# A change to a kernel

A Trainium2 kernel in raw Bass. Each change is traced through the code before it is run; then its result is given, and at the end why.

## The inputs

The reference program's inputs, by name, type and shape:

~~~text
x: float32 [4, 256, 256]
fside_BxSxS_0: float32 [4, 256, 256]
cond_512: float32 [4, 64]
L0_cond_w: float32 [256]
L0_cond_u: float32 [256]
L0_attn_W: float32 [256, 256]
L0_attn_g1: float32 [16]
L0_attn_g2: float32 [16]
L0_attn_g3: float32 [16]
L0_cond2_w: float32 [256]
L0_cond2_u: float32 [256]
L0_ffn_weight: bfloat16 [256, 256]
L0_ffn_bias: bfloat16 [256]
L1_cond_w: float32 [256]
L1_cond_u: float32 [256]
L1_attn_w_q: float32 [256, 256]
L1_attn_w_k: float32 [256, 256]
L1_attn_w_v: float32 [256, 256]
L1_attn_w_o: float32 [256, 256]
L1_cond2_w: float32 [256]
L1_cond2_u: float32 [256]
L1_ffn_w1: float32 [1024, 256]
L1_ffn_w2: float32 [256, 1024]
~~~

## The kernel

This version passes the check below. Parts that the changes do not touch are left out, as marked.

~~~python
from contextlib import ExitStack
import numpy as np
import concourse.bass as bass
from concourse import mybir
ALU = mybir.AluOpType
ACT = mybir.ActivationFunctionType
AX = mybir.AxisListType.X
F32 = mybir.dt.float32
BF16 = mybir.dt.bfloat16
F16 = mybir.dt.float16
UP = 1024.0
FP8 = mybir.dt.float8e4
P = 128
B, T, C = 4, 256, 256
HALF = C // P
TT = T // P
SEG = HALF * T
N = B * SEG
H, D = 16, 16
SLOT = 32
CH = 4
PAIRS = H // 2
# ... lines 23 to 27 left out
EPS_Q8 = 1e-6
# ... lines 29 to 33 left out
STEPS = [
    "cond_sum", "cond_tanh", "decay_exp", "ek_raw", "ekv_done", "decay_ready", "decay_edge", "prep_done",
    "pool_chain", "dve_chain", "act_chain", "pads_set",
    "m_done", "mv_done", "scan_done", "den_early", "num_early", "mid_added0", "mid_added1", "mid_added2", "back_added0", "back_added1",
    "back_added2", "ln_done", "rec_done", "gate_ready",
    "tanh_done", "a_done", "x_done",
    "proj0_done", "sq0_done", "ss0_done", "rs0_done", "k0_done", "v0_done", "ktr0_done", "kT0_done", "qT0_done",
# ... lines 41 to 47 stand in the diff
    "xqtr_done", "xqT_done", "hid_done", "relu_done", "rowscale_done", "sqr_done", "hq_done", "hqtr_done",
    "hqT_done", "ffn1_done", "res_done", "stored0", "stored1",
]
def build(nc, xT_d, kT_d, vec_d, cond_d, gains_d, gcol_d, attn0_d, ffn0_d, bias0_d, attn1_d, w1_d, w2_d,
          ident_d, rope_d, out_d):
    ctx = ExitStack()
    with ctx:
        def sb(name, shape, dt=F32):
            return ctx.enter_context(nc.sbuf_tensor(name, shape, dt))
        S = {n: ctx.enter_context(nc.semaphore(n)) for n in LOADS + STEPS}
        xT = sb("xT", [P, N])
        kT = sb("kT", [P, N])
        sg = sb("sg", [P, N])
# ... lines 61 to 63 left out
        G = [sb(f"G{l}", [P, N]) for l in range(LAYERS)]
# ... lines 65 to 79 left out
        ident = sb("ident", [P, P])
        identb = sb("identb", [P, P], BF16)
# ... lines 82 to 92 left out
        w8 = sb("w8", [P, HALF, C], BF16)
        w8q = sb("w8q", [P, HALF, C], FP8)
        bias8 = sb("bias8", [P, HALF], BF16)
        rope = sb("rope", [P, TT, 2, D])
        kp = sb("kp", [P, 2, 2 * TT * H, SLOT])
# ... lines 98 to 108 left out
        rs = sb("rs", [P, TT * H])
        pm = cond[:, 2, 0:B]
        sc8 = cond[:, 2, 8:16]
# ... lines 112 to 123 left out
        rot1 = [G[1][:, i * SEG:(i + 1) * SEG].rearrange("p (h d) -> p h d", d=D) for i in range(2)]
        rot2 = [G[1][:, (2 + i) * SEG:(3 + i) * SEG].rearrange("p (h d) -> p h d", d=D) for i in range(2)]
# ... lines 126 to 143 left out
        PM = ctx.enter_context(nc.psum_tensor("PM", [P, 2, 512], F32))
        PO = ctx.enter_context(nc.psum_tensor("PO", [P, 2, 512], F32))
        def seg(b, lo=0, n=SEG):
            return slice(b * SEG + lo, b * SEG + lo + n)
        def wkv_at(n):
# ... lines 149 to 155 stand in the diff
            return [n for at, n in WKV1.items() if at + lag == p]
        def exps(slots):
            return (slots + 1) // 2 + slots // 2 * 2 * TT
        def added(n):
            return 16 * len([m for m in range(EARLY, n + 1) if m % RING == n % RING])
        def vt_col(buf, row):
            return vt[:, buf, row, :]
# ... lines 163 to 174 stand in the diff
        @block.sync
        def _(sp):
            for b in range(B):
                sp.dma_start(kT[:, seg(b)], kT_d[:, seg(b)]).then_inc(S[f"ld_k{b}"], 16)
# ... lines 179 to 181 left out
            for b in range(B):
                sp.dma_start(xT[:, seg(b)], xT_d[:, seg(b)]).then_inc(S[f"ld_x{b}"], 16)
            sp.dma_start(w0[:], attn0_d).then_inc(S["ld_attn0"], 16)
            sp.dma_start(ident[:], ident_d).then_inc(S["ld_ident"], 16)
            sp.dma_start(gains[:], gains_d.partition_broadcast(P)).then_inc(S["ld_gains"], 16)
            sp.dma_start(gcol[:], gcol_d).then_inc(S["ld_gcol"], 16)
            sp.dma_start(w8[:], ffn0_d).then_inc(S["ld_ffn0"], 16)
            sp.dma_start(bias8[:], bias0_d).then_inc(S["ld_ffn0"], 16)
            sp.dma_start(rope[:], rope_d).then_inc(S["ld_rope"], 16)
            sp.wait_ge(S["a_done"], B)
# ... lines 192 to 202 left out
        def _(pool):
            count = [0]
            def link(ins):
                count[0] += 1
                ins.then_inc(S["pool_chain"], 1)
                pool.wait_ge(S["pool_chain"], count[0])
            def wkv(n):
                l, b, r = wkv_at(n)
                pool.wait_ge(S["mv_done"], n + 1)
                pool.wait_ge(S["scan_done"], 4 * n + 2)
                nc.gpsimd.dma_start(fwd[:, r], mid[:, r], accum_op=ALU.add).then_inc(S[f"mid_added{r}"], 16)
                pool.wait_ge(S[f"mid_added{r}"], added(n))
                pool.wait_ge(S["scan_done"], 4 * n + 4)
                nc.gpsimd.dma_start(fwd[:, r], bwd[:, r], accum_op=ALU.add).then_inc(S[f"back_added{r}"], 16)
            def v_rows(b):
# ... lines 218 to 220 left out
                nc.gpsimd.tensor_tensor(vt[:, b % 2, :, 0:D], kp[:, b % 2, 0:TT * H, 0:D],
                                        gains[:, 2, None, :].broadcast_to([P, TT * H, D]),
                                        ALU.mult).then_inc(S["v0_done"], 1)
# ... lines 224 to 228 left out
            nc.gpsimd.tensor_scalar(fb[:], cth[:], 0.05, 0.45, ALU.mult, ALU.add).then_inc(S["decay_ready"], 1)
            link(nc.gpsimd.tensor_scalar(dtf[:], cth[:], 0.25, 0.75, ALU.mult, ALU.add))
            pool.wait_ge(S["decay_exp"], 2)
            for l in range(LAYERS):
                nc.gpsimd.tensor_tensor(dec[:, l], dw[:, l, None, :].broadcast_to([P, B, HALF]),
                                        dtf[:, :, None].broadcast_to([P, B, HALF]),
                                        ALU.mult).then_inc(S["decay_ready"], 1)
            nc.gpsimd.memset(kp[:, 0], 0.0).then_inc(S["pads_set"], 1)
            nc.gpsimd.memset(kp[:, 1], 0.0).then_inc(S["pads_set"], 1)
# ... lines 238 to 240 left out
            for p in range(B * PAIRS):
                if p % PAIRS == 4 and p // PAIRS + 1 < B:
                    v_rows(p // PAIRS + 1)
                for n in steps0(p, 0):
                    wkv(n)
# ... lines 246 to 248 left out
            kq, kk = slice(0, TT * H), slice(TT * H, 2 * TT * H)
            pool.wait_ge(S["pv0_done"], B * CH)
            nc.gpsimd.memset(vt[:, :, :, D:2 * D], 1.0).then_inc(S["v_ones"], 1)
            link(nc.gpsimd.memset(kp[:, 0, kk, :], 0.0))
            link(nc.gpsimd.memset(kp[:, :, kk, D:D + 1], 1.0))
            link(nc.gpsimd.memset(kp[:, :, :, D + 1:D + 1 + TT], 0.0))
            for u in range(TT):
# ... lines 256 to 276 stand in the diff
            def tanh(s, b):
                if s == 0:
                    act.wait_ge(S[f"ld_x{b}"], 16)
                else:
                    act.wait_ge(S["x_done"], B * (s - 1) + b + 1)
                if s == 1:
                    act.wait_ge(S["proj0_done"], b + 1)
                if s == 2:
                    act.wait_ge(S["xq8_done"], b + 1)
                if s == 3:
                    act.wait_ge(S["vproj_done"], b + 1)
                nc.scalar.activation(sg[:, seg(b)], xT[:, seg(b)], ACT.Tanh, scale=0.5).then_inc(S["tanh_done"], 1)
            def prepare(n):
                l, b, r = wkv_at(n)
                if RING <= n < RING + EARLY:
                    act.wait_ge(S["den_early"], n - RING + 1)
                elif n >= RING + EARLY:
                    act.wait_ge(S[f"mid_added{r}"], added(n - RING))
                for h in range(HALF):
                    nc.scalar.activation(mid[:, r, 0, h * T:(h + 1) * T], kT[:, seg(b, h * T, T)], ACT.Exp,
# ... lines 297 to 301 left out
                nc.scalar.activation(DT[n % 2][:, 0:SEG].rearrange("p (h t) -> p h t", t=T)[:, :, 1:T],
                                     dec[:, l, b, :, None].broadcast_to([P, HALF, T - 1]),
                                     ACT.Copy).then_inc(S["prep_done"], 1)
            def wkv(n):
                l, b, r = wkv_at(n)
                if n < EARLY:
                    act.wait_ge(S["den_early"], n + 1)
                else:
                    act.wait_ge(S[f"back_added{r}"], added(n))
                nc.scalar.activation(fwd[:, r, 0], fwd[:, r, 0], ACT.Ln, bias=lnmin[:]).then_inc(S["ln_done"], 1)
                act.wait_ge(S["ln_done"], n + 1)
                nc.scalar.activation(fwd[:, r, 0], fwd[:, r, 0], ACT.Exp, scale=-1.0).then_inc(S["rec_done"], 1)
            for b in range(B):
                act.wait_ge(S[f"ld_k{b}"], 16)
                nc.scalar.activation(ek[:, seg(b)], kT[:, seg(b)], ACT.Exp).then_inc(S["ek_raw"], 1)
# ... lines 317 to 332 left out
            def rms(b):
# ... lines 334 to 337 left out
                nc.scalar.activation(sq, PM[:, 0, :], ACT.Square).then_inc(S["sq0_done"], 1)
# ... lines 339 to 345 left out
            def kT_copy(b):
                act.wait_ge(S["ktr0_done"], b + 1)
                if b >= 2:
                    act.wait_ge(S["qk0_done"], PAIRS * (b - 1))
                rows = PM[:].rearrange("p k (c t) -> p (k c) t", t=T)
                nc.scalar.activation(khigh[b % 2], rows, ACT.Copy).then_inc(S["kT0_done"], 1)
                nc.scalar.activation(qhigh[b % 2], rows, ACT.Copy, scale=gq[:]).then_inc(S["kT0_done"], 1)
            def yT_copy(b, turned, used, done):
# ... lines 354 to 356 left out
                nc.scalar.activation(yT[:], PM[:, 1, :].rearrange("p (h t) -> p h t", h=HALF),
                                     ACT.Copy).then_inc(S[done], 1)
            def rows_copy(q, ready, used, done):
# ... lines 360 to 362 left out
                nc.scalar.activation(yc[:, q % 2], PO[:, q % 2, 0:T], ACT.Copy).then_inc(S[done], 1)
            rms(0)
            wkv(1)
            act.wait_ge(S["gains_done"], 1)
            kT_copy(0)
            for p in range(SLOTS0):
                b, j = divmod(p, PAIRS)
                for n in steps0(p, 6):
                    wkv(n)
                for n in steps0(p, -1):
                    prepare(n)
                if p < B * PAIRS:
# ... lines 375 to 390 left out
                    rows_copy(p // 2 - 2, "pv0_done", "turned0_done", "rows0_done")
                if j == 2 and b + 1 < B:
                    rms(b + 1)
                if j == 5 and b + 1 < B:
# ... lines 395 to 407 stand in the diff
                act.wait_ge(S["wscale_done"], 1)
                w = (w1f, w2f)[n]
                nc.scalar.activation(w, w, ACT.Copy, scale=wsc[:, 4 + n:5 + n],
                                     bias=ROUND).then_inc(S["wround_done"], 1)
            def hqT_copy(t):
# ... lines 413 to 415 left out
                nc.scalar.activation(hqT[t % 2], PO[:, 0, :].bitcast(BF16), ACT.Copy,
# ... lines 417 to 422 left out
            def x3_copy(b):
                act.wait_ge(S["tok_done"], b + 1)
                nc.scalar.activation(x3tok[b], PM[:, 1, :].rearrange("p (u c) -> p u c", u=TT),
                                     ACT.Copy).then_inc(S["x3_done"], 1)
            for p in SLOTS1:
                b, j = p // PAIRS, p % PAIRS
                for t in ffn1_tiles(p, 4):
                    hqT_copy(t)
                for n in steps1(p, 6):
                    wkv(n)
# ... lines 433 to 435 left out
                if j == 0 and 2 <= b <= B + 1:
                    tanh(3, b - 2)
# ... lines 438 to 441 left out
                if 0 <= p < B * PAIRS:
                    if p >= 4:
                        act.wait_ge(S["pv1_done"], (p - 4) // 2 + 1)
                    for i in range(2):
                        act.wait_ge(S["s1_done"], 2 * p + i + 1)
                        nc.scalar.activation(E[:, p % 4, i, 0:384], PS[:, i, 0:384], ACT.Exp,
# ... lines 448 to 455 stand in the diff
                    if bb >= 3:
                        act.wait_ge(S["pv1_done"], CH * (bb - 2))
                    nc.scalar.activation(vt[:, bb % 3, :, 0:D], PM[:, 0, :].rearrange("p (h d) -> p h d", d=D),
# ... lines 459 to 473 stand in the diff
                    if bb >= 2:
                        act.wait_ge(S["mx_mm_done"], PAIRS * (bb - 1))
                    nc.scalar.activation(kTb[bb % 2], PM[:].rearrange("p k (c t) -> p (k c) t", t=T),
                                         ACT.Copy).then_inc(S["kTb_done"], 1)
                    nc.scalar.activation(kT1[bb % 3][:], PM[:].rearrange("p k (c t) -> p (k c) t", t=T),
                                         ACT.Copy).then_inc(S["kT1_done"], 1)
                if j == 5 and 0 <= b + 1 < B:
                    bb = b + 1
                    act.wait_ge(S["qre_done"], bb + 1)
                    if bb >= 2:
                        act.wait_ge(S["s1_done"], 2 * PAIRS * (bb - 1))
                    nc.scalar.activation(qT1[bb % 2][:, :, :], PM[:].rearrange("p k (c t) -> p (k c) t", t=T),
# ... lines 486 to 489 left out
        def _(dve):
            count = [0]
            def link(ins):
                count[0] += 1
                ins.then_inc(S["dve_chain"], 1)
                dve.wait_ge(S["dve_chain"], count[0])
            def gate(n):
                l, b, r = wkv_at(n)
                dve.wait_ge(S["rec_done"], n + 1)
                if n < EARLY:
                    dve.wait_ge(S["num_early"], n + 1)
                nc.vector.scalar_tensor_tensor(G[l][:, seg(b)], fwd[:, r, 0], 1e8, fwd[:, r, 1], ALU.min,
                                               ALU.mult).then_inc(S["gate_ready"], 1)
            def inputs(n):
                l, b, r = wkv_at(n)
                if l == 0:
                    dve.wait_ge(S["ek_raw"], b + 1)
                    dve.wait_ge(S["decay_ready"], 1)
                    link(nc.vector.tensor_scalar(vf[:, seg(b)], kT[:, seg(b)], fb[:, b:b + 1], None, ALU.mult))
                    link(nc.vector.tensor_scalar(ek[:, seg(b)], ek[:, seg(b)], EXP30, None, ALU.min))
                    nc.vector.tensor_tensor(ekv[:, seg(b)], ek[:, seg(b)], vf[:, seg(b)],
                                            ALU.mult).then_inc(S["ekv_done"], 1)
                dve.wait_ge(S["prep_done"], 3 * (n + 1))
                nc.vector.scalar_tensor_tensor(mid[:, r, 0], mid[:, r, 0], EXP30, ek[:, seg(b)], ALU.min,
                                               ALU.subtract).then_inc(S["m_done"], 1)
                dve.wait_ge(S["m_done"], n + 1)
                nc.vector.tensor_tensor(mid[:, r, 1], mid[:, r, 0], vf[:, seg(b)], ALU.mult).then_inc(S["mv_done"], 1)
                if n >= RING:
                    dve.wait_ge(S["gate_ready"], n + 1 - RING)
                dve.wait_ge(S["ekv_done"], b + 1)
            def ahead(n, i):
                l, b, r = wkv_at(n)
                src = (ek, ekv)[i]
                nc.vector.tensor_tensor_scan(fwd[:, r, i], DT[n % 2][:, 0:SEG], src[:, seg(b)], 0.0, ALU.mult,
                                             ALU.add).then_inc(S["scan_done"], 1)
            def behind(n, i):
                l, b, r = wkv_at(n)
                src = (ek, ekv)[i]
                nc.vector.tensor_tensor_scan(bwd[:, r, i][:, ::-1], DT[n % 2][:, 1:SEG + 1][:, ::-1],
                                             src[:, seg(b)][:, ::-1], 0.0, ALU.mult,
                                             ALU.add).then_inc(S["scan_done"], 1)
            def summed(n, i, done):
# ... lines 532 to 535 left out
                nc.vector.tensor_tensor(fwd[:, r, i], fwd[:, r, i], mid[:, r, i], ALU.add).then_inc(S[done], 1)
            def wkv(steps, p):
                for n in steps(p, 0):
                    inputs(n)
                for n in steps(p, 1):
                    for i in range(2):
                        ahead(n, i)
                for n in steps(p, 2):
                    for i in range(2):
                        behind(n, i)
            def gated(s, b):
                dve.wait_ge(S["tanh_done"], B * s + b + 1)
                dve.wait_ge(S["gate_ready"], B * s + b + 1)
                nc.vector.scalar_tensor_tensor(sg[:, seg(b)], sg[:, seg(b)], 1.0, G[s][:, seg(b)], ALU.add,
                                               ALU.mult).then_inc(S["a_done"], 1)
            def normed(b):
                dve.wait_ge(S["sq0_done"], b + 1)
                nc.vector.tensor_reduce(ss[:], sq.rearrange("p (h d) -> p h d", d=D), AX, ALU.add).then_inc(S["ss0_done"], 1)
# ... lines 554 to 564 left out
            def low_parts(b):
                dve.wait_ge(S["kT0_done"], 2 * b + 2)
                rows = PM[:].rearrange("p k (c t) -> p (k c) t", t=T)
                nc.vector.scalar_tensor_tensor(khl[b % 2], khigh[b % 2], gcol[:, 2:3], rows, ALU.mult,
                                               ALU.add).then_inc(S["qT0_done"], 1)
                nc.vector.scalar_tensor_tensor(qlow[b % 2], rows, gq[:], qhigh[b % 2], ALU.mult,
                                               ALU.subtract).then_inc(S["qT0_done"], 1)
            def residual(done, n, s, b):
                dve.wait_ge(S[done], n)
                nc.vector.tensor_tensor(xT[:, seg(b)], PM[:, 1, :], xT[:, seg(b)], ALU.add).then_inc(S["x_done"], 1)
            dve.wait_ge(S["ld_cond"], 16)
            nc.vector.tensor_reduce(csum[:], cond[:], AX, ALU.add).then_inc(S["cond_sum"], 1)
# ... lines 577 to 594 left out
            link(nc.vector.tensor_scalar(gq[:], gq[:], gcol[:, 0:1], gcol[:, 1:2], ALU.mult, ALU.mult))
            nc.vector.tensor_scalar(gains[:, 2], gains[:, 2], 1 / UP, None, ALU.mult).then_inc(S["gains_done"], 1)
            inputs(1)
            ahead(1, 0)
# ... lines 599 to 601 left out
            ahead(1, 1)
# ... lines 603 to 606 left out
            def sums(p):
                q = p // 2
                dve.wait_ge(S["e0_done"], exps(p + 1))
                ins = nc.vector.tensor_reduce(rsum[:, q % 2, 0:2, :],
                                              E[:, p % 4].rearrange("p i (v t) -> p i v t", v=TT), AX, ALU.add)
                ins.then_inc(S["sums_done"], 1)
            def v_over_sums(q):
# ... lines 614 to 616 left out
                link(nc.vector.reciprocal(rrec[:, q % 4], rsum[:, q % 2]))
                if c == 0:
                    dve.wait_ge(S["v0_done"], b + 1)
                rows = vt[:, b % 2].rearrange("p (v h) e -> p v h e", v=TT)[:, :, 4 * c:4 * c + 4, :]
                nc.vector.tensor_tensor(rows[:, :, :, D:2 * D], rows[:, :, :, 0:D],
                                        rrec[:, q % 4].rearrange("p g v -> p v g")[:, :, :, None]
                                        .broadcast_to([P, TT, 4, D]), ALU.mult).then_inc(S["vcols_done"], 1)
            def group_out(q):
                b, c = divmod(q, CH)
                rows = PO[:, q % 2, T:2 * T].rearrange("p (u g e) -> p u g e", u=TT, g=4)
# ... lines 627 to 629 left out
                link(nc.vector.tensor_tensor(ytmp[:], rows[:, :, :, 0:D],
                                             rrec[:, q % 4].rearrange("p g u -> p u g")[:, :, :, None]
                                             .broadcast_to([P, TT, 4, D]), ALU.mult))
                if b >= 1 and c == 0:
# ... lines 634 to 643 stand in the diff
                    v_over_sums(p // 2 - 1)
                if p % 2 == 0 and 0 <= p // 2 - 3 < B * CH:
                    group_out(p // 2 - 3)
                if j == 0 and b + 1 < B:
                    gated(0, b + 1)
# ... lines 649 to 654 left out
                wkv(steps0, p)
                if p == 2:
                    dve.wait_ge(S["ld_ffn0"], 32)
                    dve.wait_ge(S["ld_ident"], 16)
# ... lines 659 to 676 stand in the diff
            for b in range(B):
                dve.wait_ge(S["y8_done"], b + 1)
                for h in range(HALF):
# ... lines 680 to 697 stand in the diff
                if j == 0:
                    dve.wait_ge(S["qtr_done"], b + 1)
                for u, (lo, hi) in enumerate(((0, P), (P, 3 * P))):
                    at0 = max_bank(n)
                    nc.vector.tensor_reduce(kp[:, b % 2, u * H + 2 * j:u * H + 2 * j + 2, D], PS[:, at0:at0 + 2, lo:hi], AX,
                                            ALU.max, negate=True).then_inc(S["negmax_done"], 1)
            def heads_out(q):
                b, c = divmod(q, CH)
                rows = PO[:, q % 2, T:2 * T].rearrange("p (u g e) -> p u g e", u=TT, g=4)
                dve.wait_ge(S["turned1_done"], q + 1)
                link(nc.vector.reciprocal(rrec[:, q % 4].rearrange("p g u -> p u g"), rows[:, :, :, D]))
                if b >= 1 and c == 0:
                    dve.wait_ge(S["ytr1_done"], b)
                nc.vector.tensor_tensor(ytok[:, :, c * 64:(c + 1) * 64].rearrange("p u (g d) -> p u g d", g=4),
                                        rows[:, :, :, 0:D],
                                        rrec[:, q % 4].rearrange("p g u -> p u g")[:, :, :, None]
                                        .broadcast_to([P, TT, 4, D]), ALU.mult).then_inc(S["y1_done"], 1)
            def weight_abs():
                dve.wait_ge(S["ld_w1"], 16)
                link(nc.vector.tensor_reduce(wsc[:, 0:1], w1f, AX, ALU.add, apply_absolute_value=True))
                dve.wait_ge(S["ld_w2"], 16)
                nc.vector.tensor_reduce(wsc[:, 1:2], w2f, AX, ALU.add,
                                        apply_absolute_value=True).then_inc(S["wabs_done"], 1)
            def weight_scale():
                dve.wait_ge(S["wsum_done"], 1)
                link(nc.vector.tensor_scalar(wsc[:, 2:4], PM[:, 0, 0:2], 1.0 / (HID * C), EPS_BIT, ALU.mult,
                                             ALU.max))
                nc.vector.reciprocal(wsc[:, 4:6], wsc[:, 2:4]).then_inc(S["wscale_done"], 1)
            def weight_ternary(n):
                w, q = ((w1f, w1q), (w2f, w2q))[n]
                dve.wait_ge(S["wround_done"], n + 1)
                link(nc.vector.tensor_scalar(q, w, -ROUND, 1.0, ALU.add, ALU.min))
                nc.vector.tensor_scalar(q, q, -1.0, None, ALU.max).then_inc(S["wq_done"], 1)
            def quantise(b):
# ... lines 732 to 735 left out
                a = PM[:, 0, :].rearrange("p (u c) -> p u c", u=TT)
# ... lines 737 to 740 left out
                for u in range(TT):
                    link(nc.vector.tensor_scalar(xrnd[b % 2][:, u], a[:, u], f[:, 3, u:u + 1], ROUND, ALU.mult,
                                                 ALU.add))
                nc.vector.tensor_scalar(xqb[b % 2], xrnd[b % 2], -ROUND, 127.0, ALU.add,
                                        ALU.min).then_inc(S["xqb_done"], 1)
                link(nc.vector.tensor_scalar(f[:, 4], f[:, 1], wsc[:, 2:3], 1.0 / 127.0, ALU.mult, ALU.mult))
                link(nc.vector.tensor_tensor(f[:, 5], f[:, 4], f[:, 4], ALU.mult))
            def xqT_copy(b):
                dve.wait_ge(S["xqtr_done"], b + 1)
                nc.vector.tensor_copy(xqT[b].rearrange("p u k t -> p (u k t)"),
                                      PM[:, 0, 0:SEG // 2].bitcast(BF16)).then_inc(S["xqT_done"], 1)
# ... lines 752 to 759 left out
            def row_scales(t):
# ... lines 761 to 763 left out
                link(nc.vector.tensor_tensor(f[:, 7], f[:, 6], f[:, 6], ALU.mult))
                link(nc.vector.tensor_scalar(f[:, 8], f[:, 7], f[:, 5], EPS_BIT, ALU.mult, ALU.max))
                link(nc.vector.reciprocal(f[:, 9], f[:, 8]))
                link(nc.vector.tensor_scalar(f[:, 10], f[:, 9], f[:, 5], 127.0, ALU.mult, ALU.mult))
                link(nc.vector.tensor_scalar(f[:, 11], f[:, 8], wsc[:, 3:4], 1.0 / 127.0, ALU.mult, ALU.mult))
            def hidden_q(t):
# ... lines 770 to 773 left out
                nc.vector.tensor_scalar(hqb[t % 2], hsq[t % 2], fs[:, b, 10, u:u + 1], 128.0, ALU.mult,
                                        ALU.add).then_inc(S["hq_done"], 1)
            def final(t):
                b, u = divmod(t, TT)
                dve.wait_ge(S["ffn1_done"], t + 1)
                dve.wait_ge(S["x3_done"], b + 1)
                if t >= 2:
# ... lines 781 to 786 stand in the diff
                    final(t)
                if j == 0 and 2 <= b <= B + 1:
                    residual("out1_done", b - 1, 2, b - 2)
                if j == 1 and 2 <= b <= B + 1:
                    gated(3, b - 2)
                if j == 3 and 2 <= b <= B + 1:
                    quantise(b - 2)
                if j == 5 and 2 <= b <= B + 1:
                    xqT_copy(b - 2)
                for t in ffn1_tiles(p, 1):
                    relu(t)
# ... lines 798 to 810 stand in the diff
                    weight_scale()
                if 0 <= p + LEAD < B * PAIRS:
                    negmax(p + LEAD)
                if p % 2 == 0 and 0 <= p // 2 - 3 < B * CH:
# ... lines 815 to 819 left out
                wkv(steps1, p)
        @block.tensor
        def _(pe):
            def project0(b):
                pe.wait_ge(S["a_done"], b + 1)
                if b == 0:
                    pe.wait_ge(S["ld_attn0"], 16)
                else:
                    pe.wait_ge(S["qT0_done"], 2 * b)
                for u in range(TT):
                    for k in range(HALF):
                        ins = nc.tensor.matmul(PM[:, 0, u * C:(u + 1) * C], sg[:, seg(b, k * T + u * P, P)],
                                               w0[:, 0, k, :], start=(k == 0), stop=(k == HALF - 1))
                ins.then_inc(S["proj0_done"], 1)
            def turn(b, first, done, wait):
                for s, n in wait:
                    pe.wait_ge(S[s], n)
                for c in range(CH):
                    for u in range(TT):
                        src = kp[:, b % 2, first + u * H + 4 * c:first + u * H + 4 * c + 4, :]
                        at = (c % 2) * T + u * P
                        ins = nc.tensor.transpose(PM[:, c // 2, at:at + P], src.rearrange("p g s -> p (g s)"), ident[:])
                ins.then_inc(S[done], 1)
            def scores0(p):
                b, j = divmod(p, PAIRS)
                c = j // 2
                if j == 0:
                    pe.wait_ge(S["qT0_done"], 2 * b + 2)
                if p >= 2:
                    pe.wait_ge(S["e0_done"], exps(p - 1))
                for u in range(TT):
                    for i in range(2):
                        r = SLOT * (2 * (j % 2) + i)
                        for n, q in enumerate((qhigh, qlow)):
# ... lines 854 to 857 left out
            def values0(q):
# ... lines 859 to 862 left out
                for v in range(TT):
                    for g in range(4):
                        ins = nc.tensor.matmul(PO[SLOT * g:SLOT * (g + 1), q % 2, 0:T], vt[:, b % 2, v * H + 4 * c + g, :],
# ... lines 866 to 868 left out
            def turn_rows(q, ready, done):
                pe.wait_ge(S[ready], q + 1)
                for u in range(TT):
                    ins = nc.tensor.transpose(PO[:, q % 2, T + u * P:T + (u + 1) * P], yc[:, q % 2, u * P:(u + 1) * P],
                                              ident[:])
                ins.then_inc(S[done], 1)
            def turn_y(b, done, wait):
                for s, n in wait:
                    pe.wait_ge(S[s], n)
                for h in range(HALF):
                    for u in range(TT):
                        ins = nc.tensor.transpose(PM[:, 1, h * T + u * P:h * T + (u + 1) * P],
                                                  ytok[:, u, h * P:(h + 1) * P], ident[:])
                ins.then_inc(S[done], 1)
            def project_out(w, ready, n, done):
                pe.wait_ge(S[ready], n)
                for o in range(HALF):
                    for k in range(HALF):
# ... lines 887 to 892 stand in the diff
            for p in range(SLOTS0):
                b, j = divmod(p, PAIRS)
                if p < B * PAIRS:
                    scores0(p)
# ... lines 897 to 901 left out
                    project0(b + 1)
                if j == 4 and b + 1 < B:
                    turn(b + 1, 0, "ktr0_done", [("k0_done", b + 2)] + ([("x_done", b - 1)] if b >= 2 else []))
                if j == 6 and 1 <= b <= B:
# ... lines 906 to 917 stand in the diff
                for o in range(HALF):
                    for k in range(HALF):
# ... lines 920 to 925 stand in the diff
                    pe.wait_ge(S["ld_attn1"], 16)
                if b == 1:
                    pe.wait_ge(S["kT1_done"], 1)
                if b >= 2:
                    pe.wait_ge(S["qT1_done"], b - 1)
                for u in range(TT):
                    for k in range(HALF):
                        ins = nc.tensor.matmul(PM[:, u, :], sg[:, seg(b, k * T + u * P, P)],
                                               w1a[:, k, 0:2, :].rearrange("p n c -> p (n c)"),
                                               start=(k == 0), stop=(k == HALF - 1))
                    ins.then_inc(S["qkproj_done"], 1)
            def project_v(b):
                pe.wait_ge(S["rope_done"], TT * b + 1)
                for u in range(TT):
                    for k in range(HALF):
                        ins = nc.tensor.matmul(PM[:, 0, u * C:(u + 1) * C], sg[:, seg(b, k * T + u * P, P)],
                                               w1a[:, k, 2, :], start=(k == 0), stop=(k == HALF - 1))
                ins.then_inc(S["vproj_done"], 1)
            ROWS = D + 1 + TT
            def maxima(n):
                b, j = divmod(n, PAIRS)
                c = j // 2
                if j == 0:
                    pe.wait_ge(S["kTb_done"], b + 1)
                    pe.wait_ge(S["qTb_done"], b + 1)
# ... lines 951 to 982 left out
            def values1(q):
                b, c = divmod(q, CH)
                pe.wait_ge(S["e1_done"], 4 * q + 4)
                if c == 0:
                    pe.wait_ge(S["v1_done"], b + 1)
                    pe.wait_ge(S["v_ones"], 1)
# ... lines 989 to 996 left out
            def token_rows(b):
                pe.wait_ge(S["a_done"], 3 * B + b + 1)
# ... lines 999 to 1004 left out
                for n, tile in enumerate((sg, xT)):
                    for u in range(TT):
                        for k in range(HALF):
                            at = u * C + k * P
                            ins = nc.tensor.transpose(PM[:, n, at:at + P], tile[:, seg(b, k * T + u * P, P)], ident[:])
                ins.then_inc(S["tok_done"], 1)
            def turn_x(b):
                pe.wait_ge(S["xqb_done"], b + 1)
                for u in range(TT):
                    for k in range(HALF):
                        at = (u * HALF + k) * P
# ... lines 1016 to 1018 left out
            def hidden(t):
# ... lines 1020 to 1022 left out
                if t == 0:
                    pe.wait_ge(S["e1_done"], 2 * B * PAIRS)
                if t == 1:
                    pe.wait_ge(S["negmax_done"], 2 * B * PAIRS)
# ... lines 1027 to 1034 left out
            def turn_hidden(t):
# ... lines 1036 to 1040 left out
                for k in range(HID // P):
                    ins = nc.tensor.transpose(PO[:, 0, :].bitcast(BF16)[:, k * P:(k + 1) * P],
                                              hqb[t % 2][:, k * P:(k + 1) * P], identb[:])
                ins.then_inc(S["hqtr_done"], 1)
            def down(t):
# ... lines 1046 to 1049 left out
                for k in range(HID // P):
                    ins = nc.tensor.matmul(PO[:, 1, u * C:(u + 1) * C], hqT[t % 2][:, k * P:(k + 1) * P], w2q[:, k * C:(k + 1) * C],
                                           start=(k == 0), stop=(k == HID // P - 1))
                ins.then_inc(S["ffn1_done"], 1)
            for p in SLOTS1:
                b, j = p // PAIRS, p % PAIRS
                if 0 <= p < B * PAIRS:
                    scores1(p)
                if 0 <= p + LEAD < B * PAIRS:
                    maxima(p + LEAD)
                if p == 15:
                    pe.wait_ge(S["wabs_done"], 1)
                    pe.wait_ge(S["pads_set"], 4)
                    pe.wait_ge(S["qT1_done"], B - 1)
                    nc.tensor.matmul(PM[:, 0, 0:2], ones[:], wsc[:, 0:2], start=True, stop=True)\
                        .then_inc(S["wsum_done"], 1)
                if p % 2 == 1 and 0 <= (p - 5) // 2 < B * CH:
# ... lines 1067 to 1080 stand in the diff
                    turn_x(b - 2)
                if j == 5 and 0 <= b + 1 < B:
                    turn(b + 1, 0, "qre_done", [("negmax_done", 2 * PAIRS * (b + 2)), ("kT1_done", min(b + 3, B))]
                         + ([("wscale_done", 1)] if b >= 2 else [])
# ... lines 1085 to 1142 left out
~~~

## The check

Each version is built for the chip and then run in the instruction-level simulator with its race detector on. The run must end, and the outputs must be finite and agree with the reference within bounds. A version can fail by a data race, a semaphore race, a deadlock, NaN or inf, wrong values, a read of memory that it has not written, or a refusal by the build. The simulator fills memory that was never written with NaN and refuses most reads of bytes that still belong to an earlier tile.

## Change 1, to the kernel above

~~~diff
--- before.py
+++ after.py
@@ -41,7 +41,7 @@
     "gains_done", "ln_bias","qk0_done", "e0_done", "sums_done", "pv0_done", "y0_done", "ytr0_done", "yT0_done",
     "out0_done", "vcols_done", "rows0_done", "turned0_done",
     "amax_done", "w8max_done", "w8bc_done", "w8_done", "xmax_done", "xbc_done", "xq8_done", "ffn0_done", "y8_done",
-    "qkproj_done", "vproj_done", "v_ones", "rope_done", "qkp_done", "v1_done", "qtr_done", "qTb_done", "ktr_done",
+    "qkproj_done", "vproj_done", "v_ones", "rope_done", "qkp_done", "padq_done", "v1_done", "qtr_done", "qTb_done", "ktr_done",
     "kT1_done", "kTb_done", "mx_mm_done", "negmax_done", "qre_done", "qT1_done", "s1_done", "e1_done",
     "pv1_done", "rows1_done", "turned1_done", "y1_done", "ytr1_done", "yT1_done", "out1_done",
     "wabs_done", "wsum_done", "wscale_done", "wround_done", "wq_done", "tok_done", "x3_done", "xqb_done",
@@ -149,7 +149,7 @@
             return n // B, n % B, n % RING
         EARLY = 2
         WKV0 = {4 * i: EARLY + i for i in range(PAIRS)}
-        WKV1 = {4 * i - 14: EARLY + PAIRS + i for i in range(6)}
+        WKV1 = {-18: 10, -12: 11, -6: 12, -2: 13, 2: 14, 5: 15}
         def steps0(p, lag):
             return [n for at, n in WKV0.items() if at + lag == p]
         def steps1(p, lag):
@@ -163,12 +163,18 @@
         def head_rows(c, g):
             return 4 * c + g
         SLOTS0 = B * PAIRS + 9
+        AT_QK = (-16, -12, 0, 8)
+        AT_V = (-15, -11, 1, 9)
+        AT_Q = (-14, -10, 2, 10)
+        AT_K = (-13, -9, 3, 11)
         TILES = B * TT
         FFN1_SLOT = [B * PAIRS + 2 + t + (6 if t >= TILES - TT else 0) for t in range(TILES)]
         SLOTS1 = range(-2 * PAIRS, FFN1_SLOT[-1] + 7)
         LEAD = 11
         def max_bank(n):
             return 2 if n >= LEAD or (LEAD - n) % 2 == 0 else 0
+        def due(slots, p):
+            return [i for i, at in enumerate(slots) if at == p]
         def ffn1_tiles(p, lag):
             return [t for t in range(TILES) if FFN1_SLOT[t] + lag == p]
         block = ctx.enter_context(nc.Block())
@@ -256,21 +262,16 @@
                 at = D + 1 + u
                 link(nc.gpsimd.memset(kp[half[1], :, TT * H + u * H:TT * H + (u + 1) * H, at:at + 1], BLOCKED))
                 link(nc.gpsimd.memset(kp[half[0], :, u * H:(u + 1) * H, at:at + 1], 1.0))
+            for b in range(2):
+                nc.gpsimd.memset(kp[:, b, kq, D:D + 1], 0.0).then_inc(S["padq_done"], 1)
+            wkv(10)
             for p in SLOTS1:
-                b, j = p // PAIRS + 2, p % PAIRS
+                if p + 3 in AT_QK[2:]:
+                    b = AT_QK.index(p + 3)
+                    pool.wait_ge(S["qre_done"], b - 1)
+                    nc.gpsimd.memset(kp[:, b % 2, kq, D:D + 1], 0.0).then_inc(S["padq_done"], 1)
                 for n in steps1(p, 0):
                     wkv(n)
-                if j == 1 and b < B:
-                    if b >= 2:
-                        pool.wait_ge(S["qre_done"], b - 1)
-                    link(nc.gpsimd.memset(kp[:, b % 2, kq, D:D + 1], 0.0))
-                    for u in range(TT):
-                        pool.wait_ge(S["rope_done"], TT * b + u + 1)
-                        for n, rows in enumerate((kq, kk)):
-                            dst = kp[:, b % 2, rows, :][:, u * H:(u + 1) * H, 0:D]
-                            nc.gpsimd.tensor_tensor(dst, rot1[u][:, n * H:(n + 1) * H, :],
-                                                    rot2[u][:, n * H:(n + 1) * H, :],
-                                                    ALU.add).then_inc(S["qkp_done"], 1)
         @block.scalar
         def _(act):
             nc.scalar.preload_act_table_set("exp_and_others")
@@ -395,13 +396,16 @@
                     kT_copy(b + 1)
                 if j == 7 and 1 <= b <= B:
                     yT_copy(b - 1, "ytr0_done", "out0_done", "yT0_done")
-            for b in range(B):
-                tanh(1, b)
+                if p == B * PAIRS + 3:
+                    for bb in range(B - 1):
+                        tanh(1, bb)
+            tanh(1, B - 1)
             for b in range(B):
                 act.wait_ge(S["ffn0_done"], b + 1)
                 nc.scalar.activation(y8[:, b], PS[:, b, :], ACT.Copy, scale=sc8[:, 5:6]).then_inc(S["y8_done"], 1)
-            for b in range(B):
-                tanh(2, b)
+                if b >= 1:
+                    tanh(2, b - 1)
+            tanh(2, B - 1)
             prepare(min(WKV1.values()))
             nc.scalar.preload_act_table_set("natural_log_exp_and_others")
             def weight_round(n):
@@ -448,8 +452,7 @@
                                              scale=QSCALE).then_inc(S["e1_done"], 1)
                 if p % 2 == 0 and 0 <= p // 2 - 2 < B * CH:
                     rows_copy(p // 2 - 2, "pv1_done", "turned1_done", "rows1_done")
-                if j == 1 and b + 2 < B:
-                    bb = b + 2
+                for bb in due(AT_V, p):
                     if bb == 0:
                         act.wait_ge(S["pv0_done"], B * CH)
                     act.wait_ge(S["vproj_done"], bb + 1)
@@ -459,15 +462,13 @@
                                          ACT.Copy).then_inc(S["v1_done"], 1)
                 if j == 7 and 1 <= b <= B:
                     yT_copy(b - 1, "ytr1_done", "out1_done", "yT1_done")
-                if j == 2 and b + 2 < B:
-                    bb = b + 2
+                for bb in due(AT_Q, p):
                     act.wait_ge(S["qtr_done"], bb + 1)
                     if bb >= 2:
                         act.wait_ge(S["mx_mm_done"], PAIRS * (bb - 1))
                     nc.scalar.activation(qTb[bb % 2], PM[:].rearrange("p k (c t) -> p (k c) t", t=T),
                                          ACT.Copy).then_inc(S["qTb_done"], 1)
-                if j == 3 and b + 2 < B:
-                    bb = b + 2
+                for bb in due(AT_K, p):
                     act.wait_ge(S["ktr_done"], bb + 1)
                     if bb >= 3:
                         act.wait_ge(S["s1_done"], 2 * PAIRS * (bb - 2))
@@ -634,10 +635,25 @@
                     dve.wait_ge(S["ytr0_done"], b)
                 nc.vector.tensor_tensor(ytok[:, :, c * 64:(c + 1) * 64].rearrange("p u (g d) -> p u g d", g=4),
                                         rows[:, :, :, D:2 * D], ytmp[:], ALU.add).then_inc(S["y0_done"], 1)
+            def gated_max(b):
+                gated(1, b)
+                dve.wait_ge(S["a_done"], B + b + 1)
+                link(nc.vector.tensor_reduce(pm[:, b:b + 1], sg[:, seg(b)], AX, ALU.max, apply_absolute_value=True))
+            def weight8():
+                dve.wait_ge(S["w8bc_done"], 1)
+                link(nc.vector.tensor_reduce(sc8[:, 2:3], PM[:, 0, 0:P], AX, ALU.max))
+                link(nc.vector.tensor_scalar(sc8[:, 2:3], sc8[:, 2:3], EPS_Q8, None, ALU.max))
+                link(nc.vector.reciprocal(sc8[:, 6:7], sc8[:, 2:3]))
+                nc.vector.tensor_scalar(w8q[:], w8[:], sc8[:, 6:7], None, ALU.mult,
+                                        saturate=False).then_inc(S["w8_done"], 1)
             for p in range(SLOTS0):
                 b, j = divmod(p, PAIRS)
                 if j == 6 and b + 1 < B:
                     low_parts(b + 1)
+                if p == (B - 1) * PAIRS + 1:
+                    weight8()
+                if B * PAIRS + 5 <= p < 2 * B + B * PAIRS:
+                    gated_max(p - B * PAIRS - 5)
                 if 1 <= p <= B * PAIRS and (p - 1) % 2 == 0:
                     sums(p - 1)
                 if p % 2 == 0 and 0 <= p // 2 - 1 < B * CH:
@@ -659,18 +675,13 @@
                     link(nc.vector.tensor_copy(identb[:], ident[:]))
                     nc.vector.tensor_reduce(sc8[:, 0:1], w8[:].rearrange("p h c -> p (h c)"), AX, ALU.max,
                                             apply_absolute_value=True).then_inc(S["w8max_done"], 1)
-            for b in range(B):
-                gated(1, b)
-                dve.wait_ge(S["a_done"], B + b + 1)
-                link(nc.vector.tensor_reduce(pm[:, b:b + 1], sg[:, seg(b)], AX, ALU.max, apply_absolute_value=True))
+            gated_max(B - 1)
             nc.vector.tensor_reduce(sc8[:, 1:2], pm[:], AX, ALU.max).then_inc(S["xmax_done"], 1)
             dve.wait_ge(S["xbc_done"], 1)
-            link(nc.vector.tensor_reduce(sc8[:, 2:4], PM[:, 0, 0:2 * P].rearrange("p (n q) -> p n q", n=2), AX, ALU.max))
-            link(nc.vector.tensor_scalar(sc8[:, 2:4], sc8[:, 2:4], EPS_Q8, None, ALU.max))
-            link(nc.vector.tensor_tensor(sc8[:, 5:6], sc8[:, 2:3], sc8[:, 3:4], ALU.mult))
-            link(nc.vector.reciprocal(sc8[:, 6:8], sc8[:, 2:4]))
-            nc.vector.tensor_scalar(w8q[:], w8[:], sc8[:, 6:7], None, ALU.mult,
-                                    saturate=False).then_inc(S["w8_done"], 1)
+            link(nc.vector.tensor_reduce(sc8[:, 3:4], PM[:, 0, 0:P], AX, ALU.max))
+            link(nc.vector.tensor_scalar(sc8[:, 3:4], sc8[:, 3:4], EPS_Q8, None, ALU.max))
+            nc.vector.tensor_tensor(sc8[:, 5:6], sc8[:, 2:3], sc8[:, 3:4], ALU.mult)
+            link(nc.vector.reciprocal(sc8[:, 7:8], sc8[:, 3:4]))
             for b in range(B):
                 nc.vector.tensor_scalar(xq8[:, seg(b)], sg[:, seg(b)], sc8[:, 7:8], None,
                                         ALU.mult, saturate=False).then_inc(S["xq8_done"], 1)
@@ -680,18 +691,28 @@
                     link(nc.vector.tensor_scalar(y8[:, b, h * T:(h + 1) * T], y8[:, b, h * T:(h + 1) * T],
                                                  bias8[:, h:h + 1], None, ALU.add))
                 nc.vector.tensor_tensor(xT[:, seg(b)], xT[:, seg(b)], y8[:, b], ALU.add).then_inc(S["x_done"], 1)
+                if 1 <= b <= 2:
+                    gated(2, b - 1)
             def rotary(b, u):
                 ps = PM[:, u, :].rearrange("p (h d) -> p h d", d=D)
                 dve.wait_ge(S["qkproj_done"], TT * b + u + 1)
+                if b >= 2:
+                    dve.wait_ge(S["qre_done"], b - 1)
                 if b >= 1:
                     dve.wait_ge(S["qkp_done"], 2 * (TT * (b - 1) + u + 1))
                 rows, hd = 2 * H, D // 2
-                link(nc.vector.tensor_tensor(rot1[u], ps, rope[:, u, 0, None, :].broadcast_to([P, rows, D]), ALU.mult))
-                link(nc.vector.tensor_tensor(rot2[u][:, :, 0:hd], ps[:, :, hd:D],
-                                             rope[:, u, 1, None, 0:hd].broadcast_to([P, rows, hd]), ALU.mult))
+                nc.vector.tensor_tensor(rot1[u], ps, rope[:, u, 0, None, :].broadcast_to([P, rows, D]), ALU.mult)
+                nc.vector.tensor_tensor(rot2[u][:, :, 0:hd], ps[:, :, hd:D],
+                                        rope[:, u, 1, None, 0:hd].broadcast_to([P, rows, hd]), ALU.mult)
                 nc.vector.tensor_tensor(rot2[u][:, :, hd:D], ps[:, :, 0:hd],
                                         rope[:, u, 1, None, hd:D].broadcast_to([P, rows, hd]),
                                         ALU.mult).then_inc(S["rope_done"], 1)
+                dve.wait_ge(S["rope_done"], TT * b + u + 1)
+                dve.wait_ge(S["padq_done"], b + 1)
+                for n in range(2):
+                    nc.vector.tensor_tensor(kp[:, b % 2, (n * TT + u) * H:(n * TT + u + 1) * H, 0:D],
+                                            rot1[u][:, n * H:(n + 1) * H, :], rot2[u][:, n * H:(n + 1) * H, :],
+                                            ALU.add).then_inc(S["qkp_done"], 1)
             def negmax(n):
                 b, j = divmod(n, PAIRS)
                 dve.wait_ge(S["mx_mm_done"], n + 1)
@@ -781,6 +802,9 @@
                     dve.wait_ge(S[f"stored{t % 2}"], 16 * (t // 2))
                 nc.vector.scalar_tensor_tensor(otile[:, t % 2], PO[:, 1, u * C:(u + 1) * C], fs[:, b, 11, u:u + 1], x3tok[b][:, u],
                                                ALU.mult, ALU.add).then_inc(S["res_done"], 1)
+            inputs(10)
+            for i in range(2):
+                ahead(10, i)
             for p in SLOTS1:
                 b, j = p // PAIRS, p % PAIRS
                 for t in ffn1_tiles(p, 6):
@@ -798,13 +822,13 @@
                     row_scales(t)
                 for t in ffn1_tiles(p, 2):
                     hidden_q(t)
-                if j == 0 and b + 2 < B:
-                    gated(2, b + 2)
-                if j == 0 and b + 2 < B:
-                    if b == -2:
+                if p in (-3, 5):
+                    gated(2, 2 + (p + 3) // PAIRS)
+                for bb in due(AT_QK, p):
+                    if bb == 0:
                         dve.wait_ge(S["ld_rope"], 16)
                     for u in range(TT):
-                        rotary(b + 2, u)
+                        rotary(bb, u)
                 if p == 12:
                     weight_abs()
                 if p == 15:
@@ -887,6 +911,9 @@
                         ins = nc.tensor.matmul(PM[:, 1, o * T:(o + 1) * T], w[:, k, o * P:(o + 1) * P], yT[:, k, :],
                                                start=(k == 0), stop=(k == HALF - 1))
                 ins.then_inc(S[done], 1)
+            def heat(bank, n):
+                for _ in range(n):
+                    nc.tensor.matmul(bank, identb[:], identb[:, None, :].broadcast_to([P, 4, P]), start=True, stop=True)
             project0(0)
             pe.wait_ge(S["ld_ident"], 16)
             turn(0, 0, "ktr0_done", [("k0_done", 1)])
@@ -906,12 +933,16 @@
                     turn_y(b - 1, "ytr0_done", [("y0_done", CH * b), ("qT0_done", 2 * min(b + 2, B))])
                 if j == 7 and 1 <= b <= B:
                     project_out(w0[:, 1], "yT0_done", b, "out0_done")
-            pe.wait_ge(S["w8max_done"], 1)
+                if p == (B - 1) * PAIRS:
+                    pe.wait_ge(S["qT0_done"], 2 * B)
+                    pe.wait_ge(S["w8max_done"], 1)
+                    nc.tensor.matmul(PM[:, 0, 0:P], sc8[:, 0:1].broadcast_to([P, P]), ident[:],
+                                     start=True, stop=True).then_inc(S["w8bc_done"], 1)
+            heat(PO[:, 0, :], 8)
             pe.wait_ge(S["xmax_done"], 1)
-            for n in range(2):
-                ins = nc.tensor.matmul(PM[:, 0, n * P:(n + 1) * P], sc8[:, n:n + 1].broadcast_to([P, P]), ident[:],
-                                       start=True, stop=True)
-            ins.then_inc(S["xbc_done"], 1)
+            nc.tensor.matmul(PM[:, 0, 0:P], sc8[:, 1:2].broadcast_to([P, P]), ident[:],
+                             start=True, stop=True).then_inc(S["xbc_done"], 1)
+            heat(PO[:, 0, :], 3)
             pe.wait_ge(S["w8_done"], 1)
             for b in range(B):
                 pe.wait_ge(S["xq8_done"], b + 1)
@@ -920,6 +951,7 @@
                         ins = nc.tensor.matmul(PS[:, b, o * T:(o + 1) * T], w8q[:, k, o * P:(o + 1) * P],
                                                xq8[:, seg(b, k * T, T)], start=(k == 0), stop=(k == HALF - 1))
                 ins.then_inc(S["ffn0_done"], 1)
+            heat(PO[:, 0, :], 4)
             def project_qk(b):
                 pe.wait_ge(S["a_done"], 2 * B + b + 1)
                 if b == 0:
@@ -1067,14 +1099,14 @@
                     turn_rows((p - 5) // 2, "rows1_done", "turned1_done")
                 if p % 2 == 1 and 0 <= (p - 3) // 2 < B * CH:
                     values1((p - 3) // 2)
-                if j == 0 and b + 2 < B:
-                    project_qk(b + 2)
-                if j == 1 and b + 2 < B:
-                    project_v(b + 2)
-                if j == 2 and b + 2 < B:
-                    turn(b + 2, 0, "qtr_done", [("qkp_done", 2 * TT * (b + 3)), ("v1_done", b + 3)])
-                if j == 3 and b + 2 < B:
-                    turn(b + 2, TT * H, "ktr_done", [("qTb_done", b + 3)])
+                for bb in due(AT_QK, p):
+                    project_qk(bb)
+                for bb in due(AT_V, p):
+                    project_v(bb)
+                for bb in due(AT_Q, p):
+                    turn(bb, 0, "qtr_done", [("qkp_done", 2 * TT * (bb + 1)), ("padq_done", bb + 1), ("v1_done", bb + 1)])
+                for bb in due(AT_K, p):
+                    turn(bb, TT * H, "ktr_done", [("qTb_done", bb + 1)])
                 if j == 2 and 2 <= b <= B + 1:
                     token_rows(b - 2)
                 if j == 4 and 2 <= b <= B + 1:
~~~

### Trace

**Step 1, hunks in order.**
- STEPS gains `padq_done`.
- WKV1 becomes {-18:10, -12:11, -6:12, -2:13, 2:14, 5:15}.
- Slot tables AT_QK, AT_V, AT_Q, AT_K and `due` are added.
- Pool: two `padq_done` memsets and `wkv(10)` before the loop; the rotary additions leave Pool; later memsets fall at p = -3 and 5.
- ACT: `tanh(1, 0..2)` at p = 35; `tanh(2, b-1)` inside the y8 loop; the v, q and k copies follow the tables.
- DVE: `gated_max`, `weight8` (PM bank 0, sc8, w8q), an xmax part with one column, `gated(2, 0..1)` in the y8 loop, `rotary` with fewer links that now writes kp, `inputs(10)` and `ahead(10)` before the loop, `gated(2, ..)` at -3 and 5.
- PE: `heat` on PO bank 0, an early `w8bc_done` matmul at p = 24, the slot tables, and a `padq_done` wait before the q turn.

**Step 2, PM bank 0 at p = 24.** PE waits `qT0_done` 2*B = 8 and `w8max_done` 1. Count 8 comes from `low_parts(3)`, at DVE p = 22, the last reader of phase 0's final kT turn; it waits for both ACT copies (`kT0_done` 8). `w8max_done` is raised at DVE p = 2. PE's remaining printed work in this phase, `turn_y` and `project_out`, writes bank 1. `weight8` at p = 25 waits `w8bc_done`, and its first link completes the bank read. The next bank 0 write waits `xmax_done`, raised later by DVE. No bank conflict and no cycle.

**Step 3, sc8.** Column 0 is written before `w8max_done`. Column 2 goes reduce, max, reciprocal into 6, each linked, then w8q raises `w8_done`. Later, column 3 is written under links, 5 = 2 * 3, 7 = 1 / column 3. The write of column 5 has no increment. ACT reads it after `ffn0_done`, which follows `xq8_done`, which follows the linked reciprocal. Can the reciprocal's completion stand for the earlier multiply? The Trainium skill's PSUM page calls the VectorE queue strict FIFO, and its VectorE page has a next op wait for the pipe to empty. Its warning concerns a same-engine read with no wait; here the consumer is behind a later completion. The order holds.

**Step 4, gated_max.** The range is 37 <= p < 40, so b = 0, 1, 2; b = 3 follows the loop. `gated(1, 0)` waits `tanh_done` 5, raised at ACT p = 35. That tanh waits `x_done` 1 and `proj0_done` 1; b = 2 waits `x_done` 3, whose residual needs `yT_copy(2)` at ACT p = 31. The first-phase residual slot is left out. For b = 3, `tanh(1, 3)` comes after both loops' work. The reduce follows `a_done` 4+b+1. Counts stay in order: 5, 6, 7, 8.

**Step 5, heat.** It writes PO[:, 0, :], 512 fp32, one bank. Is `group_out(14)` (bank 0, DVE p = 34) still reading? `turn_y(3)` at PE p = 38 waits `y0_done` 16, which comes from `group_out(15)`, later on DVE. That closes the read, and ACT's row copies precede it. `identb` was linked at DVE p = 2, before `w8max_done`, which PE has met. PO is next consumed after new `start` groups by values1. The moving operand is [P, 4, P] bf16 with step 0 in a free dim, 512 columns, within one matmul's limit. Element counts agree; whether the builder wants equal rank is not shown by the lines.

**Step 6, y8 loop.** ACT order: y8(0), y8(1), tanh(2,0), y8(2), tanh(2,1), y8(3), tanh(2,2), tanh(2,3). DVE b = 1: `y8_done` 2, `x_done` 6, then `gated(2, 0)` waits `tanh_done` 9. ACT's tanh(2,0) waits `x_done` 5, already given at b = 0. DVE b = 2 waits `y8_done` 3, then `tanh_done` 10, whose tanh waits `x_done` 6. No cycle. `gate_ready` 10 needs n = 9, started at p = 28 with ACT's part at 34. sg is overwritten only after `xq8_done`.

**Step 7, the wkv chain.** n = 10: `prepare(10)` precedes the ACT loop; DVE `inputs(10)` waits `prep_done` 33 and follows the y8 loop, so tanh(2,3) can finish. Lag 1 would fall at -17, outside SLOTS1, hence the explicit `ahead`; `behind(10)` is at -16, inside. Pool's wkv(10) waits `scan_done` 42 and 44, met there. ACT takes 10 at -12. Ring: inputs(13) at -2 needs gate(10), inputs(14) at 2 needs gate(11), inputs(15) at 5 needs gate(12), whose ACT part is at 0. The lags of the other `prepare` calls and of `gate` are left out.
The old table kept key -14 for n = 10 beside an explicit prepare, so a small lag such as -1 would have doubled it; a lag of -3 or -4 also puts n = 11 inside the new range. This supports the table but does not prove it.

**Step 8, rotary.** The first two multiplies lose their links; the third raises `rope_done`, and DVE waits TT*b+u+1 before reading rot1 and rot2. By the FIFO argument of step 3 this covers all three, including the PM reads before `project_v` overwrites bank 0. Trips: (0,0) waits `padq_done` 1 and raises `qkp_done` to 2; (0,1) to 4; (1,0) at p = -12 waits 2 and `padq_done` 2; (2,0) at p = 0 waits `qre_done` 1, `qkp_done` 6-4=2 as a first guess.

**Step 9, correction.** For (2,0) the expression is 2*(2*1+0+1) = 6, already raised by (1,0). (3,1) waits 2*(4+1+1) = 12 and ends at 16. The q turn waits 4*(bb+1), so 4, 8, 12, 16: matching.

**Step 10, kp ownership.** Can DVE's writes meet Pool's memsets? The kk and pad memsets are linked before the two padq memsets, and DVE waits for those. For b = 2, Pool at -3 waits `qre_done` 1; PE turns it at -3 after `negmax_done` 16 (n = 7 at p = -4). For b = 3, p = 5 waits `qre_done` 2, after `negmax_done` 32 (n = 15 at p = 4). DVE's kp overwrite waits the same `qre_done`. The initial Pool wkv(10) comes after padq, so rotary(0) at -16 does not wait on it before `behind(10)`.

**Step 11, PM slots.** project_qk(1) at -12 waits `kT1_done` 1, given at -13. The qre turn at -3 waits `kT1_done` 2, given at -9. project_qk(2) at 0 waits `qT1_done` 1, given at -3; project_qk(3) at 8 waits 2, given at 5. maxima(8) at -3, maxima(16) at 5 and maxima(24) at 13 follow K copies at -9, 3 and 11. gated(2,2) at -3 and gated(2,3) at 5 precede their projections at 0 and 8.

**Step 12, weighing.** No certain fault was found. What remains is the unlinked DVE writes (a possible race report), `heat`'s operand rank, and unseen lags. The riskiest new access is DVE writing kp beside Pool's memsets, closed by `dve.wait_ge(S["padq_done"], b + 1)` with the `qre_done` wait. The forecast is that the version passes.

Verdict before the run: it passes the check (chance of passing: 80 in 100).

### Result

The version passed the check. It also gave the right result on a Trainium2 chip.

## Why change 1 passed

A near version failed with a data race:

~~~text
RaceCondition: Single-core race (core 0)
WRITE(kp) without proper synchronization with prior op WRITE(kp) which is Pool instruction #40, but this WRITE is only synchronized with Pool instructions through #32.
Prior Instruction I-174 :  PL Memset out=[dt.float32@kp_set+1024:[[4096, 128], [1, 1024]]] mode=Const constant=0  update:S[pool_chain]++1
Current Instruction I-1555 : DVE TensorTensor out=[dt.float32@kp_set+1024:[[4096, 128], [32, 16], [1, 16]]] in=[dt.float32@G1_set+256:[[2048, 128], [1, 256]], dt.float32@G1_set+1280:[[2048, 128], [1, 256]]] op=AluOpType.add  update:S[qkp_done]++1
~~~

From that version to this one:

~~~diff
--- before.py
+++ after.py
@@ -263,13 +263,14 @@
                 link(nc.gpsimd.memset(kp[half[1], :, TT * H + u * H:TT * H + (u + 1) * H, at:at + 1], BLOCKED))
                 link(nc.gpsimd.memset(kp[half[0], :, u * H:(u + 1) * H, at:at + 1], 1.0))
+            for b in range(2):
+                nc.gpsimd.memset(kp[:, b, kq, D:D + 1], 0.0).then_inc(S["padq_done"], 1)
+            wkv(10)
             for p in SLOTS1:
-                b, j = p // PAIRS + 2, p % PAIRS
+                if p + 3 in AT_QK[2:]:
+                    b = AT_QK.index(p + 3)
+                    pool.wait_ge(S["qre_done"], b - 1)
+                    nc.gpsimd.memset(kp[:, b % 2, kq, D:D + 1], 0.0).then_inc(S["padq_done"], 1)
                 for n in steps1(p, 0):
                     wkv(n)
-                if p in AT_V:
-                    b = AT_V.index(p)
-                    if b >= 2:
-                        pool.wait_ge(S["qre_done"], b - 1)
-                    nc.gpsimd.memset(kp[:, b % 2, kq, D:D + 1], 0.0).then_inc(S["padq_done"], 1)
         @block.scalar
         def _(act):
@@ -708,4 +709,5 @@
                                         ALU.mult).then_inc(S["rope_done"], 1)
                 dve.wait_ge(S["rope_done"], TT * b + u + 1)
+                dve.wait_ge(S["padq_done"], b + 1)
                 for n in range(2):
                     nc.vector.tensor_tensor(kp[:, b % 2, (n * TT + u) * H:(n * TT + u + 1) * H, 0:D],
~~~

The move most likely to break is the one that takes the `kp` additions from Pool to DVE. In the kernel before the change, Pool both cleared `kp` and added into it, behind its own `link` waits. In this version DVE writes the rows, and `dve.wait_ge(S["padq_done"], b + 1)` orders it after Pool. Pool raises `padq_done` only after `link(nc.gpsimd.memset(kp[:, 0, kk, :], 0.0))` and the other linked pad memsets have completed.

The near version lacks that wait. Its message names a Pool memset at `kp_set+1024` with 1024 elements per partition, which is the `kk` clear of buffer 0. The DVE add starts at the same offset: n = 1, u = 0 gives row 32, and 32 * 32 = 1024. DVE was ordered only through Pool instruction #32, and the memset is #40.

The place of the two memsets matters too. `rotary(0, ...)` at p = -16 comes before `behind(10)` in DVE order, while Pool's `wkv(10)` waits `scan_done` 44. With `padq_done` raised only after `wkv(10)`, the two would wait for each other (not run). The message supplies the race rule; the code supplies the order.

The trace in hindsight. The forecast was right. Step 10 decided it: the `kk` and pad memsets are linked before the first `padq_done`, and DVE waits for that count. It also saw why `wkv(10)` stands after those memsets.

Step 8 is false in "`qkp_done` 6-4=2 as a first guess": for (2,0) the value is 2 * (2 * 1 + 0 + 1) = 6, as step 9 says.

Step 7 rested on left-out lags, and step 5 left the rank of the `heat` operand open. The pass settles both for this build, and shows that the checker accepts the unlinked DVE writes of steps 3 and 8. Step 3 omitted that the Trainium skill's VectorE page denies that the drain is a data-visibility fence.

To carry over. When writes to a buffer move from the engine that also clears it to another engine, check that the new writer waits on a count raised after every clear of those bytes, and that the raising engine does not first wait for work placed behind the new writer.
